# A change to a kernel

A Trainium2 kernel in raw Bass. Each change is traced through the code before it is run; then its result is given, and at the end why.

## The inputs

From the reference program:

~~~python
kernel_name = 'mk_gnn_resnorm_d4_gnn_r32_7d5563'
~~~

The reference program's inputs, by name, type and shape:

~~~text
x: float32 [128, 512]
src: int32 [4096]
dst: int32 [4096]
edge_attr_64: float32 [4096, 64]
L0_gnn_Wq: float32 [512, 512]
L0_gnn_bq: float32 [512]
L0_gnn_Wk: float32 [512, 512]
L0_gnn_bk: float32 [512]
L0_gnn_Wv: float32 [512, 512]
L0_gnn_bv: float32 [512]
L0_gnn_Wo: float32 [512, 512]
L0_gnn_bo: float32 [512]
L0_gnn_W1: float32 [512, 1024]
L0_gnn_b1: float32 [1024]
L0_gnn_W2: float32 [1024, 512]
L0_gnn_b2: float32 [512]
L0_gnn_g1: float32 [512]
L0_gnn_be1: float32 [512]
L0_gnn_g2: float32 [512]
L0_gnn_be2: float32 [512]
L1_gnn_W1: float32 [1088, 512]
L1_gnn_b1: float32 [512]
L1_gnn_W2: float32 [512, 512]
L1_gnn_b2: float32 [512]
L1_gnn_W3: float32 [1024, 512]
L1_gnn_b3: float32 [512]
L1_gnn_W4: float32 [512, 512]
L1_gnn_b4: float32 [512]
L1_gnn_gamma: float32 [512]
L1_gnn_beta: float32 [512]
L2_gnn_W1: float32 [512, 128]
L2_gnn_b1: float32 [128]
L2_gnn_W2: float32 [128, 512]
L2_gnn_b2: float32 [512]
L3_gnn_W_self: float32 [512, 512]
L3_gnn_W_neigh: float32 [512, 512]
L3_gnn_bias: float32 [512]
L3_gnn_gamma: float32 [512]
L3_gnn_beta: float32 [512]
~~~

## The kernel

This version passes the check below. Parts that the changes do not touch are left out, as marked.

~~~python
import concourse.bass as bass
from concourse import mybir
from contextlib import ExitStack
F32 = mybir.dt.float32
F32R = mybir.dt.float32r
BF16 = mybir.dt.bfloat16
I32 = mybir.dt.int32
ALU = mybir.AluOpType
ACT = mybir.ActivationFunctionType
AX = mybir.AxisListType
P = 128
N = 128
D = 512
KC = D // P
E = 4096
ET = E // P
EDIM = 64
HEADS = 8
HEAD = D // HEADS
FF = 2 * D
FC = FF // P
HID2 = 128
EPS = 1e-5
GT = 4
GE = GT * P
G = E // GE
LAG2 = 2
LAG3 = 4
HALF = KC * GE
TINY = 2.0 ** -63
ROWS = ["L0_gnn_bv", "L0_gnn_bo", "L0_gnn_g1", "L0_gnn_be1", "L0_gnn_b2", "L0_gnn_g2", "L0_gnn_be2",
        "L1_gnn_b2", "L1_gnn_b4", "L1_gnn_gamma", "L1_gnn_beta", "L2_gnn_b2",
        "L3_gnn_bias", "L3_gnn_gamma", "L3_gnn_beta"]
COLS = [("L0_gnn_bq", KC), ("L0_gnn_bk", KC), ("L0_gnn_b1", FC), ("L1_gnn_b1", KC), ("L1_gnn_b3", KC)]
def gnn_kernel(nc, a, out):
    ctx = ExitStack()
    with ctx:
        def sb(name, shape, dt=F32):
            return ctx.enter_context(nc.sbuf_tensor(name, shape, dt))
        def sem(name):
            return ctx.enter_context(nc.semaphore(name))
        Z = sb("Z", [P, 2, 2 * HALF])
        T = sb("T", [P, 2 * HALF])
        Dg = sb("Dg", [P, GT, N], F32R)
# ... lines 45 to 50 left out
        xs = sb("xs", [P, D])
        xT = sb("xT", [P, KC, N])
        xw = sb("xw", [P, D])
        y = sb("y", [P, D])
        iota_row = sb("iota_row", [P, P])
        iota_col = sb("iota_col", [P, 1])
        ident = sb("ident", [P, P])
        dcol = sb("dcol", [P, ET], I32)
# ... lines 59 to 68 left out
        tiny = sb("tiny", [P, 1])
        small_n = sb("small_n", [P, 2, N])
        Z0, Z1 = Z[:, 0, :], Z[:, 1, :]
        def chunks(v, k):
            return v.rearrange("p (c n) -> p c n", c=k)
        def stage(*tensors):
            with ExitStack() as st:
                made = []
                for name, words, dt in tensors:
                    t = st.enter_context(nc.sbuf_tensor(name, [P, words], dt))
                    made.append(t[:, :])
            return [t for t, (name, _, _) in zip(made, tensors) if not name.startswith("pad")]
        W = KC * D
# ... lines 82 to 84 left out
        Hhi, Hlo, Mhi, Mlo, W2hi, W2lo, Ahi, Alo, Bhi, Blo, ST, DT, EAT = stage(
            ("Hhi", 2 * W, F32R),
            ("Hlo", 2 * W, F32R),
            ("Mhi", W, F32R), ("Mlo", W, F32R),
            ("W2hi", W, F32R), ("W2lo", W, F32R),
            ("Ahi", D, F32R), ("Alo", D, F32R), ("Bhi", D, F32R), ("Blo", D, F32R),
            ("ST", E, F32R), ("DT", E, F32R),
            ("EAT", E, F32R))
        WsT, WnT, tail, WsR, WnR, W4, G1, G2, W3 = stage(
            ("WsT", W, F32), ("WnT", W, F32), ("tail", 2 * W, F32), ("pad1", 5 * W, F32),
            ("WsR", W, F32), ("WnR", W, F32), ("W4", W, F32), ("G1", D, F32), ("G2", D, F32),
            ("pad2", 2 * D, F32), ("W3", 2 * W, F32))
        stage_bytes = ctx.enter_context(nc.sbuf_tensor("stages", [P, 15 * W], F32))
        Wq, Wk, Wv, Wo, W4, WsR, WnR, WsT, WnT, G1 = (chunks(w, KC) for w in (Wq, Wk, Wv, Wo, W4, WsR, WnR, WsT, WnT, G1))
        W2hi, W2lo = chunks(W2hi, KC), chunks(W2lo, KC)
        W3 = chunks(W3, 2 * KC)
        Hhi, Hlo = (h.rearrange("p (a k n) -> p a k n", a=2, k=KC) for h in (Hhi, Hlo))
        Mhi, Mlo = chunks(Mhi, GT), chunks(Mlo, GT)
# ... lines 103 to 115 left out
        ffT = chunks(MB[:, 2 * D:4 * D], FC)
        xb = MA[:, D:2 * D]
        xb_late = tail[:, 7 * D:8 * D]
        Wc_raw = y
        idrow = [idrow0[0:1, :], T[0:1, :].bitcast(I32)]
        rowvec8 = chunks(rowvec8[0:1, :], 8)
        rowvec = sb("rowvec", [1, 2, D])
        ux = tail[:, 0:D]
        zu = tail[:, D:2 * D]
        tu = tail[:, 2 * D:3 * D]
        uT = chunks(tail[:, 3 * D:4 * D], KC)
        aggT = chunks(tail[:, 4 * D:5 * D], KC)
        agg_sb = tail[:, 5 * D:6 * D]
        r1g = tail[:, 6 * D + HID2:6 * D + 2 * HID2]
        p1g = tail[:, 6 * D + 2 * HID2:6 * D + 3 * HID2]
        nmT = chunks(tail[:, 7 * D:8 * D], KC)
        bank = [ctx.enter_context(nc.psum_tensor(f"bank{i}", [P, D], F32)) for i in range(8)]
        AGG, ST1, ST2 = bank[0], [bank[1], bank[2], bank[7]], bank[3:7]
        def quarter(b, j):
            return b[:, P * j:P * (j + 1)]
        col = {}
        at = 0
# ... lines 138 to 143 left out
        S = {}
        for name in ("x_in ids_in vecs_in ea_in wq_in wk_in wv_in wo_in f1_in f2_in w1ab_in wc_in w2_in w3_in w4_in g_in ws_in wn_in b1g_in "
                     "out_stored consts ident_ready x_transposed xT_ready cols_done cols_ready q_done k_done v_done "
                     "qk_ready v_ready onehot_bf ct_done ct_read scores_done scores_read s_centred exp_done attn_ready ao_done ao_ready wo_done "
                     "stat_ready rstd_ready nx_ready nT_done nT_ready f1_done ff_ready f2_done "
                     "ids_row bc_ready st_ready ea_hi ea_split ea_T ea_Tready w2_hi w2_split c_split ab_done ab_ready "
                     "graphT_ready graphT_done graph_ready deg_ready dinv_ready "
                     "z1_done z1_read z2_done z2_read sig1 sig2 log1 log2 tanh1 tanh2 h_mul h_hi h_lo m_mul m_hi m_lo m_lo_last m_oh agg_done st1_all "
                     "ux_done ux_ready agg_ready aggT_done aggT_ready u_done zu_ready u_act u_ready o_done "
                     "g0_done g0_ready g1_done g1_ready g2_done g2_ready g3_done nm_done nm_ready l3_done wt_done wt_ready y_final "
                     "dve_chain act_chain pool_chain").split():
            S[name] = sem(name)
        row_in = [sem(f"row_in{i}") for i in range(10)]
        row_out = sem("row_out")
        block = ctx.enter_context(nc.Block())
        def w_view(w):
            return w.rearrange("(c p) n -> p c n", p=P)
        def hop(eng, name):
            n = [0]
            def link(ins):
                n[0] += 1
                ins.then_inc(S[name], 1)
                eng.wait_ge(S[name], n[0])
            return link
        def z1(g):
            return chunks(Z[:, g % 2, 0:HALF], KC)
        def z2(g):
            return chunks(Z[:, g % 2, HALF:], GT)
        def units(g, j=0):
            return KC * g + j + (KC if g else 0)
        T1, T2 = chunks(T[:, 0:HALF], KC), chunks(T[:, HALF:], GT)
        @block.sync
        def _(sp):
            sp.dma_start(xs[:, :], a["x"]).then_inc(S["x_in"], 16)
            sp.dma_start(dcol[:, :], a["dst"].rearrange("(p t) -> p t", p=P)).then_inc(S["ids_in"], 16)
            sp.dma_start(Wq, w_view(a["L0_gnn_Wq"])).then_inc(S["wq_in"], 16)
            sp.wait_ge(S["vecs_in"], 16 * len(COLS))
            sp.dma_start(Wk, w_view(a["L0_gnn_Wk"])).then_inc(S["wk_in"], 16)
            sp.dma_start(ea_raw, a["edge_attr_64"].rearrange("(p t) n -> p t n", p=P)).then_inc(S["ea_in"], 16)
            sp.dma_start(Wv, w_view(a["L0_gnn_Wv"])).then_inc(S["wv_in"], 16)
            sp.dma_start(Wo, w_view(a["L0_gnn_Wo"])).then_inc(S["wo_in"], 16)
            sp.wait_ge(S["bc_ready"], 2)
            sp.dma_start(F1, w_view(a["L0_gnn_W1"])).then_inc(S["f1_in"], 16)
            sp.wait_ge(S["st_ready"], 2)
            sp.dma_start(W1ab, w_view(a["L1_gnn_W1"][0:2 * D, :])).then_inc(S["w1ab_in"], 16)
            sp.wait_ge(S["ea_split"], 1)
            sp.dma_start(W2raw, w_view(a["L1_gnn_W2"])).then_inc(S["w2_in"], 16)
            sp.wait_ge(S["ea_T"], 8)
            sp.dma_start(F2, w_view(a["L0_gnn_W2"])).then_inc(S["f2_in"], 16)
            for i in range(8, 15):
                if i >= 10:
                    sp.wait_ge(row_out, i - 1)
                sp.dma_start(rowvec[0:1, i % 2, :], a[ROWS[i]].rearrange("(o n) -> o n", o=1)).then_inc(row_in[8 + i % 2], 16)
            sp.wait_ge(S["z1_done"], units(G))
            sp.dma_start(W3, w_view(a["L1_gnn_W3"])).then_inc(S["w3_in"], 16)
            sp.dma_start(W4, w_view(a["L1_gnn_W4"])).then_inc(S["w4_in"], 16)
            sp.dma_start(G1, w_view(a["L2_gnn_W1"])).then_inc(S["g_in"], 16)
            sp.dma_start(G2, a["L2_gnn_W2"]).then_inc(S["g_in"], 16)
            sp.dma_start(WsR, w_view(a["L3_gnn_W_self"])).then_inc(S["ws_in"], 16)
            sp.dma_start(WnR, w_view(a["L3_gnn_W_neigh"])).then_inc(S["wn_in"], 16)
            sp.wait_ge(S["y_final"], 1)
            sp.dma_start(out, y[:, :]).then_inc(S["out_stored"], 16)
            sp.wait_ge(S["out_stored"], 16)
        @block.gpsimd
        def _(pool):
            chain = hop(pool, "pool_chain")
            pool.iota(iota_row[:, :], pattern=[[1, P]], base=0, channel_multiplier=0,
                      allow_small_or_imprecise_dtypes=True).then_inc(S["consts"], 1)
            pool.iota(iota_col[:, :], pattern=[[0, 1]], base=0, channel_multiplier=1,
                      allow_small_or_imprecise_dtypes=True).then_inc(S["consts"], 1)
            pool.memset(mhalf[:, :], -0.5).then_inc(S["consts"], 1)
            pool.wait_ge(S["consts"], 3)
            def row(i):
                if i < 8:
                    pool.wait_ge(row_in[i], 16)
                    src = rowvec8[:, i, :]
                else:
                    pool.wait_ge(row_in[8 + i % 2], 16 * (i // 2 - 3))
                    src = rowvec[0:1, i % 2, :]
                pool.partition_broadcast(rows[:, slot[ROWS[i]], :], src).then_inc(row_out, 1)
            def inverse_root(k, src, dst, ready, signal):
                pool.wait_ge(ready, k)
                pool.tensor_tensor(dst, src, mhalf[:, :], ALU.pow).then_inc(signal, 1)
            norms = [0]
            def norm():
                norms[0] += 1
                inverse_root(norms[0], mv[:, 1:2], rstd[:, :], S["stat_ready"], S["rstd_ready"])
            pool.wait_ge(S["ids_row"], 32)
            pool.partition_broadcast(src_bc, idrow[0]).then_inc(S["bc_ready"], 1)
            pool.partition_broadcast(dst_bc, idrow[1]).then_inc(S["bc_ready"], 1)
            row(0)
            pool.wait_ge(S["ea_hi"], 1)
            pool.tensor_tensor(EAs[:, :, EDIM:], ea_raw, EAs[:, :, 0:EDIM], ALU.subtract).then_inc(S["ea_split"], 1)
            for i in range(1, 8):
                row(i)
            inverse_root(1, small[:, 1:2], small[:, 2:3], S["deg_ready"], S["dinv_ready"])
            norm()
            pool.wait_ge(S["w2_hi"], 1)
            pool.tensor_tensor(W2lo[:, :, :], W2raw, W2hi.bitcast(F32), ALU.subtract).then_inc(S["w2_split"], 1)
            norm()
            norm()
            pool.wait_ge(S["nx_ready"], 3)
            for i in range(8, 15):
                row(i)
            def low(dst, z, high, signal):
                pool.tensor_tensor(dst, z, high.bitcast(F32), ALU.subtract).then_inc(signal, 1)
            for s in range(G + LAG2):
                if 1 <= s < G:
                    for h in range(2):
                        pool.wait_ge(S["h_hi"], 2 * s + h + 1)
                        e = slice(GE // 2 * h, GE // 2 * (h + 1))
                        low(Hlo[:, s % 2, :, e], z1(s)[:, :, e], Hhi[:, s % 2, :, e], S["h_lo"])
                if s >= LAG2:
                    g = s - LAG2
                    for h in range(1 if g == G - 1 else 2):
                        pool.wait_ge(S["m_hi"], 2 * g + h + 1)
                        t = slice(GT // 2 * h, GT // 2 * (h + 1))
                        low(Mlo[:, t, :], z2(g)[:, t, :], Mhi[:, t, :], S["m_lo"])
            for _ in range(5):
                norm()
        @block.scalar
        def _(act):
            act.dma_start(scol[:, :], a["src"].rearrange("(p t) -> p t", p=P)).then_inc(S["ids_in"], 16)
            act.dma_start(idrow[1], a["dst"].rearrange("(o n) -> o n", o=1)).then_inc(S["ids_row"], 16)
            act.dma_start(idrow[0], a["src"].rearrange("(o n) -> o n", o=1)).then_inc(S["ids_row"], 16)
            for name, k in COLS:
# ... lines 270 to 275 left out
            def bias_out(dst, src, name, j, func=ACT.Identity):
                return act.activation(dst, src, func, bias=cols[:, col[name] + j:col[name] + j + 1])
# ... lines 278 to 300 left out
            act.wait_ge(S["w2_in"], 16)
            act.activation(W2hi[:, :, :], W2raw, ACT.Copy).then_inc(S["w2_hi"], 1)
            def mish(g1, g2):
                t2 = T1 if g2 == G - 1 else T2
                if g1 is not None:
                    act.wait_ge(S["z1_read"], units(g1 + 1))
                    if g1 >= 1:
                        act.wait_ge(S["h_mul"], 2 * g1)
                    act.activation(T1, z1(g1), ACT.Sigmoid, scale=-1.0).then_inc(S["sig1"], 1)
                if g2 is not None:
                    for h in range(2):
                        act.wait_ge(S["z2_read"], GT * g2 + 2 * (h + 1))
                        if g2 == G - 1:
                            act.wait_ge(S["h_mul"], 2 * G)
                        elif g2 >= 1:
                            act.wait_ge(S["m_mul"], 2 * g2)
                        t = slice(2 * h, 2 * (h + 1))
                        act.activation(t2[:, t, :], z2(g2)[:, t, :], ACT.Sigmoid, scale=-1.0).then_inc(S["sig2"], 1)
                if g1 is not None:
                    act.wait_ge(S["sig1"], g1 + 2)
                    act.activation(T1, T1, ACT.Ln, bias=tiny[:, 0:1]).then_inc(S["log1"], 1)
                if g2 is not None:
                    act.wait_ge(S["sig2"], 2 * (g2 + 1))
                    act.activation(t2, t2, ACT.Ln, bias=tiny[:, 0:1]).then_inc(S["log2"], 1)
                act.preload_act_table_set("sigmoid_and_others")
                if g1 is not None:
                    act.wait_ge(S["log1"], g1 + 2)
                    for h in range(2):
                        e = slice(GE // 2 * h, GE // 2 * (h + 1))
                        act.activation(T1[:, :, e], T1[:, :, e], ACT.Tanh, scale=-1.0).then_inc(S["tanh1"], 1)
                if g2 is not None:
                    act.wait_ge(S["log2"], g2 + 1)
                    for h in range(2):
                        t = slice(2 * h, 2 * (h + 1))
                        act.activation(t2[:, t, :], t2[:, t, :], ACT.Tanh, scale=-1.0).then_inc(S["tanh2"], 1)
            for h in range(2):
                e = slice(GE // 2 * h, GE // 2 * (h + 1))
                act.wait_ge(S["z1_read"], KC * (h + 1))
                act.activation(T1[:, :, e], z1(0)[:, :, e], ACT.Sigmoid, scale=-1.0).then_inc(S["sig1"], 1)
                act.wait_ge(S["sig1"], h + 1)
                act.activation(T1[:, :, e], T1[:, :, e], ACT.Ln, bias=tiny[:, 0:1]).then_inc(S["log1"], 1)
                act.preload_act_table_set("sigmoid_and_others")
                act.wait_ge(S["log1"], h + 1)
                act.activation(T1[:, :, e], T1[:, :, e], ACT.Tanh, scale=-1.0).then_inc(S["tanh1"], 1)
            for g in range(1, G - 1):
                mish(g, g - LAG2 if g >= LAG2 else None)
            mish(G - 1, None)
            for g in range(G - 1 - LAG2, G):
                mish(None, g)
            act.wait_ge(S["zu_ready"], 1)
            act.activation(tu, zu, ACT.Sigmoid, scale=-1.0).then_inc(S["act_chain"], 1)
            act.wait_ge(S["act_chain"], 1)
            act.activation(tu, tu, ACT.Ln, bias=tiny[:, 0:1]).then_inc(S["act_chain"], 1)
            act.wait_ge(S["act_chain"], 2)
            act.activation(tu, tu, ACT.Tanh, scale=-1.0).then_inc(S["u_act"], 1)
        @block.tensor
        def _(pe):
            mm = nc.tensor.matmul
            def transpose4(dst, src, signal):
                for c in range(KC):
                    last = nc.tensor.transpose(quarter(dst, c), src[:, P * c:P * (c + 1)], ident[:, :])
                last.then_inc(signal, 1)
            def nodes_by(dst, lhs, rhs, signal, parts=KC):
                for c in range(parts):
                    last = mm(dst[:, :], lhs[:, c, :], rhs[:, c, :], start=c == 0, stop=c == parts - 1)
                last.then_inc(signal, 1)
            def features_by(dst, j0, js, w, rhs, parts, signal, c0=0):
                for j in js:
                    for c in range(parts):
                        last = mm(quarter(dst, j - j0), w[:, c0 + c, P * j:P * (j + 1)], rhs[:, c, :], start=c == 0, stop=c == parts - 1)
                last.then_inc(signal, 1)
            pe.wait_ge(S["ident_ready"], 1)
            pe.wait_ge(S["x_in"], 16)
            transpose4(bank[1], xs, S["x_transposed"])
            pe.wait_ge(S["vecs_in"], 16 * len(COLS))
            nc.tensor.transpose(bank[7][:, 0:24], vecs[:, :], ident[0:24, 0:24]).then_inc(S["cols_done"], 1)
            pe.wait_ge(S["xT_ready"], 1)
            pe.wait_ge(S["wq_in"], 16)
# ... lines 379 to 393 left out
            def edge_transposes(lo, hi):
                for q in range(lo, hi):
                    if q >= 2:
                        pe.wait_ge(S["ea_Tready"], q - 1)
                    for k in range(4):
                        last = nc.tensor.transpose(quarter(bank[5 + q % 2], k), EAs[:, 4 * q + k, :], ident[:, :])
                    last.then_inc(S["ea_T"], 1)
# ... lines 401 to 432 left out
            pe.wait_ge(S["ab_ready"], 2)
            pe.wait_ge(S["c_split"], 1)
            pe.wait_ge(S["w2_split"], 1)
            def first_layer(g):
                halves = 2 if g == 0 else 1
                width = GE // halves
                for i in range(halves * KC):
                    half, j = i // KC, i % KC
                    edges = slice(GE * g + width * half, GE * g + width * (half + 1))
                    u = units(g) + i
                    if u >= 3:
                        pe.wait_ge(S["z1_read"], u - 2)
                    f = slice(P * j, P * (j + 1))
                    terms = [(Chi, EAT), (Clo, EAT), (Ahi, ST), (Alo, ST), (Bhi, DT), (Blo, DT)]
                    for k, (w, x) in enumerate(terms):
                        if u == 0 and w is Bhi:
                            pe.wait_ge(S["ab_ready"], 4)
                        last = mm(ST1[u % 3][:, 0:width], w[:, f], x[:, edges], start=k == 0, stop=k == len(terms) - 1)
                    last.then_inc(S["z1_done"], 1)
            def second_layer(g, h):
                pe.wait_ge(S["h_lo"], 2 * g + h + 1)
                hh, hl = Hhi[:, g % 2], Hlo[:, g % 2]
                for t in (2 * h, 2 * h + 1):
                    if g >= 1:
                        pe.wait_ge(S["z2_read"], GT * (g - 1) + t + 1)
                    e = slice(P * t, P * (t + 1))
                    for c in range(KC):
                        for i, (x, w) in enumerate([(hh, W2hi), (hh, W2lo), (hl, W2hi)]):
                            last = mm(ST2[t][:, :], x[:, c, e], w[:, c, :], start=c == 0 and i == 0, stop=c == KC - 1 and i == 2)
                    last.then_inc(S["z2_done"], 1)
            def sum_messages(g):
                pe.wait_ge(S["m_oh"], g + 1)
                for t in range(GT):
                    pe.wait_ge(S["m_lo"], 2 * g + (1 if t < GT // 2 or g == G - 1 else 2))
                    if g == G - 1 and t == GT // 2:
                        pe.wait_ge(S["m_lo_last"], 1)
                    mm(AGG[:, :], Dg[:, t, :], Mhi[:, t, :], start=g == 0 and t == 0, stop=False)
                    last = mm(AGG[:, :], Dg[:, t, :], Mlo[:, t, :], start=False, stop=g == G - 1 and t == GT - 1)
                last.then_inc(S["agg_done"], 1)
            def turn(q):
                w = WsR if q < KC else WnR
                if q >= 2:
                    pe.wait_ge(S["wt_ready"], q - 1)
                for k in range(KC):
                    last = nc.tensor.transpose(quarter(bank[3 + q % 2], k), w[:, k, P * (q % KC):P * (q % KC + 1)], ident[:, :])
                last.then_inc(S["wt_done"], 1)
            for s in range(G + LAG2):
                if s < G:
                    first_layer(s)
                if s >= LAG2:
                    second_layer(s - LAG2, 0)
                    if LAG3 <= s <= G:
                        sum_messages(s - LAG3)
                    second_layer(s - LAG2, 1)
            sum_messages(G - 3)
            pe.wait_ge(S["w3_in"], 16)
            pe.wait_ge(S["z1_read"], units(G))
            features_by(bank[7], 0, range(KC), W3, xT, KC, S["ux_done"])
            sum_messages(G - 2)
            pe.wait_ge(S["ws_in"], 16)
            pe.wait_ge(S["wn_in"], 16)
            pe.wait_ge(S["z2_read"], GT * G)
            for q in range(2 * KC):
                turn(q)
            sum_messages(G - 1)
            pe.wait_ge(S["agg_ready"], 1)
            transpose4(bank[1], agg_sb, S["aggT_done"])
            pe.wait_ge(S["aggT_ready"], 1)
            features_by(bank[2], 0, range(KC), W3, aggT, KC, S["u_done"], c0=KC)
            pe.wait_ge(S["u_ready"], 1)
            pe.wait_ge(S["w4_in"], 16)
            nodes_by(bank[5], uT, W4, S["o_done"])
            pe.wait_ge(S["nx_ready"], 5)
            for j in range(KC):
                last = mm(quarter(bank[1], j), xs[:, P * j:P * (j + 1)], Ahat[:, :], start=True, stop=True)
            last.then_inc(S["g0_done"], 1)
            pe.wait_ge(S["g0_ready"], 1)
            pe.wait_ge(S["g_in"], 32)
            for c in range(KC):
                last = mm(bank[3][:, 0:HID2], xT[:, c, :], G1[:, c, :], start=c == 0, stop=c == KC - 1)
            last.then_inc(S["g1_done"], 1)
            pe.wait_ge(S["g1_ready"], 1)
            mm(bank[4][:, 0:N], r1g, Ahat[:, :], start=True, stop=True).then_inc(S["g2_done"], 1)
            pe.wait_ge(S["g2_ready"], 1)
            mm(bank[5][:, :], p1g, G2, start=True, stop=True).then_inc(S["g3_done"], 1)
# ... lines 518 to 530 left out
        def _(dve):
# ... lines 532 to 534 left out
            def norm(src, dst):
                norms[0] += 1
                chain(v.bn_stats(stats[:, :], src))
                chain(v.bn_aggr(mv[:, :], stats[:, :]))
                v.tensor_scalar(mv[:, 1:2], mv[:, 1:2], EPS, None, ALU.add).then_inc(S["stat_ready"], 1)
                dve.wait_ge(S["rstd_ready"], norms[0])
                return v.tensor_scalar(dst, src, mv[:, 0:1], rstd[:, 0:1], ALU.subtract, ALU.mult)
            def norm_gain(src, dst, gain, plus):
                norms[0] += 1
                chain(v.bn_stats(stats[:, :], src))
                chain(v.bn_aggr(mv[:, :], stats[:, :]))
                v.tensor_scalar(mv[:, 1:2], mv[:, 1:2], EPS, None, ALU.add).then_inc(S["stat_ready"], 1)
                chain(v.scalar_tensor_tensor(out=src, in0=src, scalar=mv[:, 0:1], in1=gain, op0=ALU.subtract, op1=ALU.mult))
                dve.wait_ge(S["rstd_ready"], norms[0])
                return v.scalar_tensor_tensor(out=dst, in0=src, scalar=rstd[:, 0:1], in1=plus, op0=ALU.mult, op1=ALU.add)
            def r(name):
                return rows[:, slot[name], :]
# ... lines 552 to 560 left out
            def node_hot(one, ids):
                v.tensor_scalar(one[:, :].rearrange("n (t p) -> n t p", p=P), ids.rearrange("n (p t) -> n t p", p=P),
                                iota_col[:, 0:1], None, ALU.is_equal).then_inc(S["st_ready"], 1)
# ... lines 564 to 627 left out
            def z1_out(g, j):
                dve.wait_ge(S["z1_done"], units(g, j) + 1)
                if j == 0 and g >= 2:
                    dve.wait_ge(S["h_lo"], 2 * (g - 1))
                c = col["L1_gnn_b1"] + j
                v.tensor_scalar(z1(g)[:, j, :], ST1[units(g, j) % 3][:, :], cols[:, c:c + 1], None, ALU.add).then_inc(S["z1_read"], 1)
            def z1_out_half(h, j):
                u = KC * h + j
                dve.wait_ge(S["z1_done"], u + 1)
                c = col["L1_gnn_b1"] + j
                v.tensor_scalar(z1(0)[:, j, GE // 2 * h:GE // 2 * (h + 1)], ST1[u % 3][:, 0:GE // 2], cols[:, c:c + 1], None,
                                ALU.add).then_inc(S["z1_read"], 1)
            def z2_out(g, t):
                dve.wait_ge(S["z2_done"], GT * g + t + 1)
                if t == 0 and g >= 2:
                    dve.wait_ge(S["m_lo"], 2 * (g - 1))
                v.tensor_tensor(z2(g)[:, t, :], ST2[t][:, :], r("L1_gnn_b2"), ALU.add).then_inc(S["z2_read"], 1)
            def h_product(g, h):
                e = slice(GE // 2 * h, GE // 2 * (h + 1))
                dve.wait_ge(S["tanh1"], 2 * g + h + 1)
                v.tensor_tensor(z1(g)[:, :, e], z1(g)[:, :, e], T1[:, :, e], ALU.mult).then_inc(S["h_mul"], 1)
            def h_high(g, h):
                e = slice(GE // 2 * h, GE // 2 * (h + 1))
                dve.wait_ge(S["h_mul"], 2 * g + h + 1)
                if g >= 2:
                    dve.wait_ge(S["z2_done"], GT * (g - 1))
                v.tensor_copy(Hhi[:, g % 2, :, e], z1(g)[:, :, e]).then_inc(S["h_hi"], 1)
                if g == 0:
                    dve.wait_ge(S["h_hi"], h + 1)
                    v.tensor_tensor(Hlo[:, 0, :, e], z1(0)[:, :, e], Hhi[:, 0, :, e].bitcast(F32), ALU.subtract).then_inc(S["h_lo"], 1)
            def m_product(g, h):
                t = slice(2 * h, 2 * (h + 1))
                dve.wait_ge(S["tanh2"], 2 * g + h + 1)
                v.tensor_tensor(z2(g)[:, t, :], z2(g)[:, t, :], (T1 if g == G - 1 else T2)[:, t, :], ALU.mult).then_inc(S["m_mul"], 1)
            def one_hot(g):
                if g >= 1:
                    dve.wait_ge(S["agg_done"], g)
                v.tensor_tensor(Dg[:, :, :], dcol[:, GT * g:GT * (g + 1)].unsqueeze(2).to_broadcast([P, GT, N]),
                                iota_row[:, :].unsqueeze(1).to_broadcast([P, GT, N]), ALU.is_equal).then_inc(S["m_oh"], 1)
            def m_high(g, h):
                t = slice(2 * h, 2 * (h + 1))
                dve.wait_ge(S["m_mul"], 2 * g + h + 1)
                v.tensor_copy(Mhi[:, t, :], z2(g)[:, t, :]).then_inc(S["m_hi"], 1)
                if g == G - 1 and h == 1:
                    dve.wait_ge(S["m_hi"], 2 * g + h + 1)
                    v.tensor_tensor(Mlo[:, t, :], z2(g)[:, t, :], Mhi[:, t, :].bitcast(F32), ALU.subtract).then_inc(S["m_lo_last"], 1)
            for s in range(G + LAG2 + 1):
                gh, g2, gm = s - 1, s - LAG2, s - 1 - LAG2
                if s == 0:
                    for i in range(2 * KC):
                        z1_out_half(i // KC, i % KC)
                elif s < G:
                    for j in range(KC):
                        z1_out(s, j)
                late = s >= G
                if 0 <= gh < G:
                    h_product(gh, 0)
                    h_high(gh, 0)
                if 0 <= g2 < G:
                    z2_out(g2, 0)
                if 0 <= gh < G:
                    h_product(gh, 1)
                    h_high(gh, 1)
                if 0 <= g2 < G:
                    z2_out(g2, 1)
                    if late:
                        z2_out(g2, 2)
                        z2_out(g2, 3)
                if gm >= 0:
                    if gm == G - 1:
                        for q in range(2 * KC):
                            dve.wait_ge(S["wt_done"], q + 1)
                            if q == 0:
                                dve.wait_ge(S["z2_done"], GT * G)
                            v.tensor_copy((WsT if q < KC else WnT)[:, q % KC, :], bank[3 + q % 2][:, :]).then_inc(S["wt_ready"], 1)
                        one_hot(gm)
                    m_product(gm, 0)
                if 0 <= g2 < G and not late:
                    z2_out(g2, 2)
                if gm == G - 1:
                    m_high(gm, 0)
                if gm >= 0:
                    m_product(gm, 1)
                if 0 <= g2 < G and not late:
                    z2_out(g2, 3)
                if gm >= 0:
                    if gm < G - 1:
                        one_hot(gm)
                        m_high(gm, 0)
                    m_high(gm, 1)
            dve.wait_ge(S["ux_done"], 1)
            c = col["L1_gnn_b3"]
            v.tensor_tensor(chunks(ux, KC), bank[7][:, :].rearrange("p (j n) -> p j n", j=KC),
                            cols[:, c:c + KC].unsqueeze(2).to_broadcast([P, KC, N]), ALU.add).then_inc(S["ux_ready"], 1)
            dve.wait_ge(row_out, 15)
            chain(v.tensor_tensor(xw[:, :], xs[:, :], r("L1_gnn_b4"), ALU.add))
            chain(v.tensor_tensor(xb_late, xs[:, :], r("L1_gnn_beta"), ALU.add))
            dve.wait_ge(S["agg_done"], G)
            v.tensor_copy(agg_sb, AGG[:, :]).then_inc(S["agg_ready"], 1)
            dve.wait_ge(S["aggT_done"], 1)
            v.tensor_copy(aggT.rearrange("p c n -> p (c n)"), bank[1][:, :]).then_inc(S["aggT_ready"], 1)
            dve.wait_ge(S["u_done"], 1)
            dve.wait_ge(S["ux_ready"], 1)
            v.tensor_tensor(zu, bank[2][:, :], ux, ALU.add).then_inc(S["zu_ready"], 1)
            dve.wait_ge(S["u_act"], 1)
            v.tensor_tensor(uT.rearrange("p c n -> p (c n)"), zu, tu, ALU.mult).then_inc(S["u_ready"], 1)
            dve.wait_ge(S["o_done"], 1)
            chain(v.tensor_tensor(y[:, :], bank[5][:, :], xw[:, :], ALU.add))
            chain(norm_gain(y[:, :], y[:, :], r("L1_gnn_gamma"), xb_late))
            norm(y[:, :], xs[:, :]).then_inc(S["nx_ready"], 2)
            dve.wait_ge(S["g0_done"], 1)
            v.tensor_copy(xT[:, :, :].rearrange("p c n -> p (c n)"), bank[1][:, :]).then_inc(S["g0_ready"], 1)
# ... lines 740 to 760 left out
def kernel(**inputs):
# ... lines 762 to 767 left out
    for name, value in inputs.items():
        v = np.ascontiguousarray(value)
        arrays[f"in_{name}"] = v
        args[name] = nc.dram_tensor(f"in_{name}", v.shape, mb.dt.from_np(v.dtype), kind="ExternalInput").ap()
    out = nc.dram_tensor("out_0", (N, D), F32, kind="ExternalOutput").ap()
# ... lines 773 to 776 left out
~~~

## The check

Each version is built for the chip and then run in the instruction-level simulator with its race detector on. The run must end, and the outputs must be finite and agree with the reference within bounds. A version can fail by a data race, a semaphore race, a deadlock, NaN or inf, wrong values, a read of memory that it has not written, or a refusal by the build. The simulator fills memory that was never written with NaN and refuses most reads of bytes that still belong to an earlier tile. The race detector takes semaphore waits and drains, with what follows from them, as order. Queue order serves between TensorE's matmuls and transposes, except in the row-tile case below; on another engine it does not order a compute instruction's write after an earlier compute instruction's read, whatever the distance. It also counts as data races, when nothing orders them, two engines on one PSUM bank and 32-partition quadrant, reads included; two matmuls from different row tiles of one tiling mode into one bank and quadrant; and two Pool instructions in which different Q7 cores both read or both write the same 16 partitions, the cores being counted from each operand's start partition. A wait on an engine's compute instruction covers its earlier compute instructions. Most reads of SBUF or PSUM bytes last written under another tensor's name are refused, padding included.

## Change 1, to the kernel above

~~~diff
--- before.py
+++ after.py
@@ -28,6 +28,7 @@
 LAG3 = 4
 HALF = KC * GE
 TINY = 2.0 ** -63
+TOP = 11.0
 ROWS = ["L0_gnn_bv", "L0_gnn_bo", "L0_gnn_g1", "L0_gnn_be1", "L0_gnn_b2", "L0_gnn_g2", "L0_gnn_be2",
         "L1_gnn_b2", "L1_gnn_b4", "L1_gnn_gamma", "L1_gnn_beta", "L2_gnn_b2",
         "L3_gnn_bias", "L3_gnn_gamma", "L3_gnn_beta"]
@@ -116,6 +117,8 @@
         ffT = chunks(MB[:, 2 * D:4 * D], FC)
         xb = MA[:, D:2 * D]
         xb_late = tail[:, 7 * D:8 * D]
+        Dg6, Dg7 = chunks(y[:, :], GT), chunks(xw[:, :], GT)
+        den = [tail[:, 2 * D:3 * D], tail[:, 3 * D:4 * D]]
         Wc_raw = y
         idrow = [idrow0[0:1, :], T[0:1, :].bitcast(I32)]
         rowvec8 = chunks(rowvec8[0:1, :], 8)
@@ -131,6 +134,7 @@
         nmT = chunks(tail[:, 7 * D:8 * D], KC)
         bank = [ctx.enter_context(nc.psum_tensor(f"bank{i}", [P, D], F32)) for i in range(8)]
         AGG, ST1, ST2 = bank[0], [bank[1], bank[2], bank[7]], bank[3:7]
+        TURN = (bank[3], bank[4], bank[6], bank[0])
         def quarter(b, j):
             return b[:, P * j:P * (j + 1)]
         col = {}
@@ -148,7 +152,7 @@
                      "stat_ready rstd_ready nx_ready nT_done nT_ready f1_done ff_ready f2_done "
                      "ids_row bc_ready st_ready ea_hi ea_split ea_T ea_Tready w2_hi w2_split c_split ab_done ab_ready "
                      "graphT_ready graphT_done graph_ready deg_ready dinv_ready "
-                     "z1_done z1_read z2_done z2_read sig1 sig2 log1 log2 tanh1 tanh2 h_mul h_hi h_lo m_mul m_hi m_lo m_lo_last m_oh agg_done st1_all "
+                     "z1_done z1_read z2_done z2_read sig1 sig2 log1 log2 tanh1 tanh2 h_mul h_hi h_lo m_mul m_hi m_lo m_oh oh_late e_exp e_top e_q e_den e_inv e_zq e_zq_last m_exp agg_done st1_all "
                      "ux_done ux_ready agg_ready aggT_done aggT_ready u_done zu_ready u_act u_ready o_done "
                      "g0_done g0_ready g1_done g1_ready g2_done g2_ready g3_done nm_done nm_ready l3_done wt_done wt_ready y_final "
                      "dve_chain act_chain pool_chain").split():
@@ -255,10 +259,15 @@
                         low(Hlo[:, s % 2, :, e], z1(s)[:, :, e], Hhi[:, s % 2, :, e], S["h_lo"])
                 if s >= LAG2:
                     g = s - LAG2
-                    for h in range(1 if g == G - 1 else 2):
+                    if g >= G - 2:
+                        continue
+                    for h in range(2):
                         pool.wait_ge(S["m_hi"], 2 * g + h + 1)
                         t = slice(GT // 2 * h, GT // 2 * (h + 1))
                         low(Mlo[:, t, :], z2(g)[:, t, :], Mhi[:, t, :], S["m_lo"])
+            for t in range(GT - 1):
+                pool.wait_ge(S["e_q"], t + 1)
+                pool.tensor_tensor(z2(G - 1)[:, t, :], z2(G - 1)[:, t, :], T2[:, t, :], ALU.mult).then_inc(S["e_zq"], 1)
             for _ in range(5):
                 norm()
         @block.scalar
@@ -301,7 +310,6 @@
             act.wait_ge(S["w2_in"], 16)
             act.activation(W2hi[:, :, :], W2raw, ACT.Copy).then_inc(S["w2_hi"], 1)
             def mish(g1, g2):
-                t2 = T1 if g2 == G - 1 else T2
                 if g1 is not None:
                     act.wait_ge(S["z1_read"], units(g1 + 1))
                     if g1 >= 1:
@@ -310,18 +318,16 @@
                 if g2 is not None:
                     for h in range(2):
                         act.wait_ge(S["z2_read"], GT * g2 + 2 * (h + 1))
-                        if g2 == G - 1:
-                            act.wait_ge(S["h_mul"], 2 * G)
-                        elif g2 >= 1:
+                        if g2 >= 1:
                             act.wait_ge(S["m_mul"], 2 * g2)
                         t = slice(2 * h, 2 * (h + 1))
-                        act.activation(t2[:, t, :], z2(g2)[:, t, :], ACT.Sigmoid, scale=-1.0).then_inc(S["sig2"], 1)
+                        act.activation(T2[:, t, :], z2(g2)[:, t, :], ACT.Sigmoid, scale=-1.0).then_inc(S["sig2"], 1)
                 if g1 is not None:
                     act.wait_ge(S["sig1"], g1 + 2)
                     act.activation(T1, T1, ACT.Ln, bias=tiny[:, 0:1]).then_inc(S["log1"], 1)
                 if g2 is not None:
                     act.wait_ge(S["sig2"], 2 * (g2 + 1))
-                    act.activation(t2, t2, ACT.Ln, bias=tiny[:, 0:1]).then_inc(S["log2"], 1)
+                    act.activation(T2, T2, ACT.Ln, bias=tiny[:, 0:1]).then_inc(S["log2"], 1)
                 act.preload_act_table_set("sigmoid_and_others")
                 if g1 is not None:
                     act.wait_ge(S["log1"], g1 + 2)
@@ -332,7 +338,7 @@
                     act.wait_ge(S["log2"], g2 + 1)
                     for h in range(2):
                         t = slice(2 * h, 2 * (h + 1))
-                        act.activation(t2[:, t, :], t2[:, t, :], ACT.Tanh, scale=-1.0).then_inc(S["tanh2"], 1)
+                        act.activation(T2[:, t, :], T2[:, t, :], ACT.Tanh, scale=-1.0).then_inc(S["tanh2"], 1)
             for h in range(2):
                 e = slice(GE // 2 * h, GE // 2 * (h + 1))
                 act.wait_ge(S["z1_read"], KC * (h + 1))
@@ -345,14 +351,32 @@
             for g in range(1, G - 1):
                 mish(g, g - LAG2 if g >= LAG2 else None)
             mish(G - 1, None)
-            for g in range(G - 1 - LAG2, G):
-                mish(None, g)
+            mish(None, G - 3)
+            for h in range(2):
+                act.wait_ge(S["z2_read"], GT * (G - 2) + 2 * (h + 1))
+                act.wait_ge(S["h_mul"], 2 * G)
+                t = slice(2 * h, 2 * (h + 1))
+                act.activation(T1[:, t, :], z2(G - 2)[:, t, :], ACT.Sigmoid, scale=-1.0).then_inc(S["sig2"], 1)
+            act.wait_ge(S["sig2"], 2 * (G - 1))
+            act.activation(T1, T1, ACT.Ln, bias=tiny[:, 0:1]).then_inc(S["log2"], 1)
+            act.preload_act_table_set("exp_and_others")
+            def last_exp(t):
+                act.wait_ge(S["e_top"], t + 1)
+                act.activation(T2[:, t, :], T2[:, t, :], ACT.Exp).then_inc(S["e_exp"], 1)
+            last_exp(0)
+            act.wait_ge(S["log2"], G - 1)
+            for h in range(2):
+                t = slice(2 * h, 2 * (h + 1))
+                act.activation(T1[:, t, :], T1[:, t, :], ACT.Tanh, scale=-1.0).then_inc(S["tanh2"], 1)
+                last_exp(h + 1)
+            last_exp(3)
             act.wait_ge(S["zu_ready"], 1)
-            act.activation(tu, zu, ACT.Sigmoid, scale=-1.0).then_inc(S["act_chain"], 1)
-            act.wait_ge(S["act_chain"], 1)
-            act.activation(tu, tu, ACT.Ln, bias=tiny[:, 0:1]).then_inc(S["act_chain"], 1)
-            act.wait_ge(S["act_chain"], 2)
-            act.activation(tu, tu, ACT.Tanh, scale=-1.0).then_inc(S["u_act"], 1)
+            act.activation(tu, tu, ACT.Exp).then_inc(S["u_act"], 1)
+            for q in range(2 * KC):
+                if q == 0:
+                    act.wait_ge(S["z2_done"], GT * G)
+                act.wait_ge(S["wt_done"], q + 1)
+                act.activation((WsT if q < KC else WnT)[:, q % KC, :], TURN[q % 4][:, :], ACT.Copy).then_inc(S["wt_ready"], 1)
         @block.tensor
         def _(pe):
             mm = nc.tensor.matmul
@@ -369,6 +393,10 @@
                     for c in range(parts):
                         last = mm(quarter(dst, j - j0), w[:, c0 + c, P * j:P * (j + 1)], rhs[:, c, :], start=c == 0, stop=c == parts - 1)
                 last.then_inc(signal, 1)
+            def keep_warm(n, b):
+                idle = ident[:, :].bitcast(BF16)
+                for _ in range(n):
+                    mm(b[:, :], idle[:, 0:P], idle.unsqueeze(1).to_broadcast([P, 2, 2 * P]), start=True, stop=True)
             pe.wait_ge(S["ident_ready"], 1)
             pe.wait_ge(S["x_in"], 16)
             transpose4(bank[1], xs, S["x_transposed"])
@@ -433,10 +461,10 @@
             pe.wait_ge(S["ab_ready"], 2)
             pe.wait_ge(S["c_split"], 1)
             pe.wait_ge(S["w2_split"], 1)
-            def first_layer(g):
+            def first_layer(g, lo=0, hi=None):
                 halves = 2 if g == 0 else 1
                 width = GE // halves
-                for i in range(halves * KC):
+                for i in range(lo, halves * KC if hi is None else hi):
                     half, j = i // KC, i % KC
                     edges = slice(GE * g + width * half, GE * g + width * (half + 1))
                     u = units(g) + i
@@ -463,51 +491,70 @@
             def sum_messages(g):
                 pe.wait_ge(S["m_oh"], g + 1)
                 for t in range(GT):
-                    pe.wait_ge(S["m_lo"], 2 * g + (1 if t < GT // 2 or g == G - 1 else 2))
-                    if g == G - 1 and t == GT // 2:
-                        pe.wait_ge(S["m_lo_last"], 1)
+                    pe.wait_ge(S["m_lo"], 2 * g + (1 if t < GT // 2 else 2))
                     mm(AGG[:, :], Dg[:, t, :], Mhi[:, t, :], start=g == 0 and t == 0, stop=False)
-                    last = mm(AGG[:, :], Dg[:, t, :], Mlo[:, t, :], start=False, stop=g == G - 1 and t == GT - 1)
+                    last = mm(AGG[:, :], Dg[:, t, :], Mlo[:, t, :], start=False, stop=False)
                 last.then_inc(S["agg_done"], 1)
+            def sum_late(g, t):
+                return mm(AGG[:, :], (Dg6 if g == G - 2 else Dg7)[:, t, :], z2(g)[:, t, :], start=False, stop=g == G - 1 and t == GT - 1)
             def turn(q):
                 w = WsR if q < KC else WnR
-                if q >= 2:
-                    pe.wait_ge(S["wt_ready"], q - 1)
+                if q >= 4:
+                    pe.wait_ge(S["wt_ready"], q - 3)
                 for k in range(KC):
-                    last = nc.tensor.transpose(quarter(bank[3 + q % 2], k), w[:, k, P * (q % KC):P * (q % KC + 1)], ident[:, :])
+                    last = nc.tensor.transpose(quarter(TURN[q % 4], k), w[:, k, P * (q % KC):P * (q % KC + 1)], ident[:, :])
                 last.then_inc(S["wt_done"], 1)
-            for s in range(G + LAG2):
+            first_layer(0)
+            first_layer(1)
+            first_layer(2, 0, 1)
+            second_layer(0, 0)
+            first_layer(2, 1, 2)
+            second_layer(0, 1)
+            first_layer(2, 2, KC)
+            for s in range(LAG2 + 1, G + LAG2):
                 if s < G:
                     first_layer(s)
-                if s >= LAG2:
-                    second_layer(s - LAG2, 0)
-                    if LAG3 <= s <= G:
-                        sum_messages(s - LAG3)
-                    second_layer(s - LAG2, 1)
+                second_layer(s - LAG2, 0)
+                if LAG3 <= s <= G:
+                    sum_messages(s - LAG3)
+                second_layer(s - LAG2, 1)
             sum_messages(G - 3)
             pe.wait_ge(S["w3_in"], 16)
             pe.wait_ge(S["z1_read"], units(G))
-            features_by(bank[7], 0, range(KC), W3, xT, KC, S["ux_done"])
-            sum_messages(G - 2)
-            pe.wait_ge(S["ws_in"], 16)
-            pe.wait_ge(S["wn_in"], 16)
-            pe.wait_ge(S["z2_read"], GT * G)
-            for q in range(2 * KC):
-                turn(q)
-            sum_messages(G - 1)
+            features_by(bank[7], 0, (0, 1), W3, xT, KC, S["ux_done"])
+            pe.wait_ge(S["oh_late"], 2)
+            for t in range(GT):
+                pe.wait_ge(S["m_mul"], 2 * (G - 2) + (1 if t < GT // 2 else 2))
+                sum_late(G - 2, t)
+            for t in range(GT):
+                pe.wait_ge(S["m_exp"], t + 1)
+                last = sum_late(G - 1, t)
+            last.then_inc(S["agg_done"], 1)
+            features_by(bank[7], 0, (2,), W3, xT, KC, S["ux_done"])
             pe.wait_ge(S["agg_ready"], 1)
             transpose4(bank[1], agg_sb, S["aggT_done"])
+            features_by(bank[7], 0, (3,), W3, xT, KC, S["ux_done"])
             pe.wait_ge(S["aggT_ready"], 1)
             features_by(bank[2], 0, range(KC), W3, aggT, KC, S["u_done"], c0=KC)
+            pe.wait_ge(S["ws_in"], 16)
+            pe.wait_ge(S["z2_read"], GT * G)
+            for q in range(KC):
+                turn(q)
+            keep_warm(12, bank[7])
             pe.wait_ge(S["u_ready"], 1)
             pe.wait_ge(S["w4_in"], 16)
             nodes_by(bank[5], uT, W4, S["o_done"])
+            pe.wait_ge(S["wn_in"], 16)
+            for q in range(KC, 2 * KC):
+                turn(q)
+            keep_warm(12, bank[7])
             pe.wait_ge(S["nx_ready"], 5)
             for j in range(KC):
                 last = mm(quarter(bank[1], j), xs[:, P * j:P * (j + 1)], Ahat[:, :], start=True, stop=True)
             last.then_inc(S["g0_done"], 1)
             pe.wait_ge(S["g0_ready"], 1)
             pe.wait_ge(S["g_in"], 32)
+            pe.wait_ge(S["wt_ready"], 2 * KC)
             for c in range(KC):
                 last = mm(bank[3][:, 0:HID2], xT[:, c, :], G1[:, c, :], start=c == 0, stop=c == KC - 1)
             last.then_inc(S["g1_done"], 1)
@@ -658,79 +705,127 @@
             def m_product(g, h):
                 t = slice(2 * h, 2 * (h + 1))
                 dve.wait_ge(S["tanh2"], 2 * g + h + 1)
-                v.tensor_tensor(z2(g)[:, t, :], z2(g)[:, t, :], (T1 if g == G - 1 else T2)[:, t, :], ALU.mult).then_inc(S["m_mul"], 1)
+                v.tensor_tensor(z2(g)[:, t, :], z2(g)[:, t, :], (T1 if g == G - 2 else T2)[:, t, :], ALU.mult).then_inc(S["m_mul"], 1)
             def one_hot(g):
-                if g >= 1:
+                if 1 <= g < G - 2:
                     dve.wait_ge(S["agg_done"], g)
-                v.tensor_tensor(Dg[:, :, :], dcol[:, GT * g:GT * (g + 1)].unsqueeze(2).to_broadcast([P, GT, N]),
-                                iota_row[:, :].unsqueeze(1).to_broadcast([P, GT, N]), ALU.is_equal).then_inc(S["m_oh"], 1)
+                dst, signal = {G - 2: (Dg6, S["oh_late"]), G - 1: (Dg7, S["oh_late"])}.get(g, (Dg[:, :, :], S["m_oh"]))
+                v.tensor_tensor(dst, dcol[:, GT * g:GT * (g + 1)].unsqueeze(2).to_broadcast([P, GT, N]),
+                                iota_row[:, :].unsqueeze(1).to_broadcast([P, GT, N]), ALU.is_equal).then_inc(signal, 1)
             def m_high(g, h):
                 t = slice(2 * h, 2 * (h + 1))
                 dve.wait_ge(S["m_mul"], 2 * g + h + 1)
                 v.tensor_copy(Mhi[:, t, :], z2(g)[:, t, :]).then_inc(S["m_hi"], 1)
-                if g == G - 1 and h == 1:
-                    dve.wait_ge(S["m_hi"], 2 * g + h + 1)
-                    v.tensor_tensor(Mlo[:, t, :], z2(g)[:, t, :], Mhi[:, t, :].bitcast(F32), ALU.subtract).then_inc(S["m_lo_last"], 1)
-            for s in range(G + LAG2 + 1):
+            def h_out(g, h):
+                h_product(g, h)
+                h_high(g, h)
+            for i in range(2 * KC):
+                z1_out_half(i // KC, i % KC)
+            for j in range(3):
+                z1_out(1, j)
+            h_out(0, 0)
+            z1_out(1, 3)
+            h_out(0, 1)
+            z1_out(2, 0)
+            z2_out(0, 0)
+            z2_out(0, 1)
+            z1_out(2, 1)
+            z2_out(0, 2)
+            z2_out(0, 3)
+            z1_out(2, 2)
+            h_out(1, 0)
+            z1_out(2, 3)
+            h_out(1, 1)
+            for s in range(LAG2 + 1, G):
                 gh, g2, gm = s - 1, s - LAG2, s - 1 - LAG2
-                if s == 0:
-                    for i in range(2 * KC):
-                        z1_out_half(i // KC, i % KC)
-                elif s < G:
-                    for j in range(KC):
-                        z1_out(s, j)
-                late = s >= G
-                if 0 <= gh < G:
-                    h_product(gh, 0)
-                    h_high(gh, 0)
-                if 0 <= g2 < G:
-                    z2_out(g2, 0)
-                if 0 <= gh < G:
-                    h_product(gh, 1)
-                    h_high(gh, 1)
-                if 0 <= g2 < G:
-                    z2_out(g2, 1)
-                    if late:
-                        z2_out(g2, 2)
-                        z2_out(g2, 3)
-                if gm >= 0:
-                    if gm == G - 1:
-                        for q in range(2 * KC):
-                            dve.wait_ge(S["wt_done"], q + 1)
-                            if q == 0:
-                                dve.wait_ge(S["z2_done"], GT * G)
-                            v.tensor_copy((WsT if q < KC else WnT)[:, q % KC, :], bank[3 + q % 2][:, :]).then_inc(S["wt_ready"], 1)
-                        one_hot(gm)
-                    m_product(gm, 0)
-                if 0 <= g2 < G and not late:
-                    z2_out(g2, 2)
-                if gm == G - 1:
-                    m_high(gm, 0)
-                if gm >= 0:
-                    m_product(gm, 1)
-                if 0 <= g2 < G and not late:
-                    z2_out(g2, 3)
-                if gm >= 0:
-                    if gm < G - 1:
-                        one_hot(gm)
-                        m_high(gm, 0)
-                    m_high(gm, 1)
-            dve.wait_ge(S["ux_done"], 1)
+                for j in range(KC):
+                    z1_out(s, j)
+                h_out(gh, 0)
+                z2_out(g2, 0)
+                h_out(gh, 1)
+                z2_out(g2, 1)
+                m_product(gm, 0)
+                z2_out(g2, 2)
+                m_product(gm, 1)
+                z2_out(g2, 3)
+                one_hot(gm)
+                m_high(gm, 0)
+                m_high(gm, 1)
+            h_out(G - 1, 0)
+            z2_out(G - 2, 0)
+            h_out(G - 1, 1)
+            for t in range(1, GT):
+                z2_out(G - 2, t)
+            m_product(G - 3, 0)
+            m_product(G - 3, 1)
+            one_hot(G - 3)
+            m_high(G - 3, 0)
+            m_high(G - 3, 1)
+            one_hot(G - 2)
+            one_hot(G - 1)
+            def last_out(t):
+                z2_out(G - 1, t)
+                dve.wait_ge(S["z2_read"], GT * (G - 1) + t + 1)
+                if t == 0:
+                    dve.wait_ge(S["m_mul"], 2 * (G - 2))
+                v.tensor_scalar(T2[:, t, :], z2(G - 1)[:, t, :], TOP, None, ALU.min).then_inc(S["e_top"], 1)
+            last_out(0)
+            last_out(1)
+            def last_tiles(*tiles):
+                for t in tiles:
+                    dve.wait_ge(S["e_exp"], t + 1)
+                    v.scalar_tensor_tensor(out=T2[:, t, :], in0=T2[:, t, :], scalar=2.0, in1=T2[:, t, :],
+                                           op0=ALU.add, op1=ALU.mult).then_inc(S["e_q"], 1)
+                for t in tiles:
+                    dve.wait_ge(S["e_q"], t + 1)
+                    if t >= 2:
+                        dve.wait_ge(S["m_exp"], t - 1)
+                    v.tensor_scalar(den[t % 2], T2[:, t, :], 2.0, None, ALU.add).then_inc(S["e_den"], 1)
+                    if t == GT - 1:
+                        v.tensor_tensor(z2(G - 1)[:, t, :], z2(G - 1)[:, t, :], T2[:, t, :], ALU.mult).then_inc(S["e_zq_last"], 1)
+                for t in tiles:
+                    dve.wait_ge(S["e_den"], t + 1)
+                    v.reciprocal(den[t % 2], den[t % 2]).then_inc(S["e_inv"], 1)
+            def last_quotients(*tiles):
+                for t in tiles:
+                    dve.wait_ge(S["e_inv"], t + 1)
+                    if t < GT - 1:
+                        dve.wait_ge(S["e_zq"], t + 1)
+                    else:
+                        dve.wait_ge(S["e_zq_last"], 1)
+                    v.tensor_tensor(z2(G - 1)[:, t, :], z2(G - 1)[:, t, :], den[t % 2], ALU.mult).then_inc(S["m_exp"], 1)
+            dve.wait_ge(S["z2_done"], GT * (G - 1))
+            last_tiles(0, 1)
+            last_out(2)
+            m_product(G - 2, 0)
+            m_product(G - 2, 1)
+            last_quotients(0, 1)
+            last_out(3)
+            last_tiles(2)
+            last_tiles(3)
+            last_quotients(2, 3)
+            dve.wait_ge(S["agg_done"], G - 1)
+            v.tensor_copy(agg_sb, AGG[:, :]).then_inc(S["agg_ready"], 1)
+            dve.wait_ge(row_out, 15)
+            chain(v.tensor_tensor(xw[:, :], xs[:, :], r("L1_gnn_b4"), ALU.add))
+            dve.wait_ge(S["aggT_done"], 1)
+            v.tensor_copy(aggT.rearrange("p c n -> p (c n)"), bank[1][:, :]).then_inc(S["aggT_ready"], 1)
+            dve.wait_ge(S["ux_done"], 3)
             c = col["L1_gnn_b3"]
             v.tensor_tensor(chunks(ux, KC), bank[7][:, :].rearrange("p (j n) -> p j n", j=KC),
                             cols[:, c:c + KC].unsqueeze(2).to_broadcast([P, KC, N]), ALU.add).then_inc(S["ux_ready"], 1)
-            dve.wait_ge(row_out, 15)
-            chain(v.tensor_tensor(xw[:, :], xs[:, :], r("L1_gnn_b4"), ALU.add))
             chain(v.tensor_tensor(xb_late, xs[:, :], r("L1_gnn_beta"), ALU.add))
-            dve.wait_ge(S["agg_done"], G)
-            v.tensor_copy(agg_sb, AGG[:, :]).then_inc(S["agg_ready"], 1)
-            dve.wait_ge(S["aggT_done"], 1)
-            v.tensor_copy(aggT.rearrange("p c n -> p (c n)"), bank[1][:, :]).then_inc(S["aggT_ready"], 1)
             dve.wait_ge(S["u_done"], 1)
             dve.wait_ge(S["ux_ready"], 1)
-            v.tensor_tensor(zu, bank[2][:, :], ux, ALU.add).then_inc(S["zu_ready"], 1)
+            chain(v.tensor_tensor(zu, bank[2][:, :], ux, ALU.add))
+            v.tensor_scalar(tu, zu, TOP, None, ALU.min).then_inc(S["zu_ready"], 1)
             dve.wait_ge(S["u_act"], 1)
-            v.tensor_tensor(uT.rearrange("p c n -> p (c n)"), zu, tu, ALU.mult).then_inc(S["u_ready"], 1)
+            uTf = uT.rearrange("p c n -> p (c n)")
+            chain(v.scalar_tensor_tensor(out=tu, in0=tu, scalar=2.0, in1=tu, op0=ALU.add, op1=ALU.mult))
+            v.tensor_tensor(uTf, zu, tu, ALU.mult)
+            chain(v.tensor_scalar(tu, tu, 2.0, None, ALU.add))
+            chain(v.reciprocal(tu, tu))
+            v.tensor_tensor(uTf, uTf, tu, ALU.mult).then_inc(S["u_ready"], 1)
             dve.wait_ge(S["o_done"], 1)
             chain(v.tensor_tensor(y[:, :], bank[5][:, :], xw[:, :], ALU.add))
             chain(norm_gain(y[:, :], y[:, :], r("L1_gnn_gamma"), xb_late))
~~~

### Trace

1. Diff in order.
 - TOP is added. Dg6/Dg7 are views of y/xw, den is tail words 2D:4D, and TURN is banks 3, 4, 6, 0.
 - Semaphores: m_lo_last goes; oh_late, e_* and m_exp come.
 - Pool: Mlo work stops after g=5; three z2(7)*T2 products are added.
 - ACT: g=6 uses T1, g=7 uses Exp on T2 tiles, u uses Exp on tu, and ACT now drains TURN into WsT/WnT.
 - PE: keep_warm on bank 7, a reordered prologue, fp32 sum_late, ux in three pieces, turns moved.
 - DVE: unrolled schedule, last_out/last_tiles/last_quotients, agg copy before ux, and a new u formula ending in uTf.

2. Prologue counts. units(1)=8 and units(2)=12. PE unit 12 needs z1_read 10. DVE issues 8 halves plus z1_out(1,0..2), giving 11, before h_out(0,0). PE second_layer(0,0) needs h_lo 1, which h_high(0,0) gives. Unit 13 needs 11, unit 14 needs 12 and unit 15 needs 13; DVE reads unit 11, then unit 12 at z1_out(2,0), then unit 13 at z1_out(2,1). ACT mish(1) needs z1_read 12 and h_mul 2, both reached before h_out(1,0) waits for tanh1 3. No cycle.

3. Middle, s=4. PE runs first_layer(4), second_layer(2,0), sum_messages(0), second_layer(2,1). sum_messages(0) needs m_oh 1 and m_lo 1, 2, fed by DVE at s=3 and Pool. one_hot(1) waits for agg_done 1. At the end, sum_messages(4) runs at s=8 and frees one_hot(5). Pool at s=7 handles g=5, m_hi 11 and 12. agg_done totals 6 from sum_messages plus 1, and DVE waits for G-1=7. That matches.

4. Last groups on ACT. log2 gets 6 from mish and 1 more, and the wait is 7. sig2 reaches 14, waited as 2*(G-1)=14. last_exp(0) needs e_top 1, which depends on z2_done 29, m_lo 12 and m_mul 12, all behind earlier work. last_exp(2) needs last_out(2), which follows last_tiles(0,1), which needs e_exp 1, 2; these are issued before it. last_exp(3) follows tanh2 14, so m_product(6,1) is not blocked. No deadlock.

5. den in the stage area. With W=4D, Hlo covers 8D..16D and tail covers the same bytes. tail 2D:4D lies in Hlo parity 0, last read by second_layer(6). DVE waits `z2_done, GT * (G - 1)` = 28 before last_tiles. Reuse of den for t=2, 3 waits for m_exp 1, 2. agg_sb (5D:6D, parity 1) is written after agg_done 7, behind second_layer(7) on PE. These close.

6. Do Pool and DVE collide on z2(7)? Pool's product for t waits for e_q t+1; the DVE min that read the tile was finished through e_top and e_exp. The quotient waits for e_zq t+1, and for t=3 e_zq_last. Pool and DVE only both read T2. T2's min-write waits for m_mul 12, so m_product(5) has read it. T1 for g=6 waits for h_mul 16. Closed.

7. Dg6 and Dg7. Both are written by DVE before oh_late 2, and PE waits for 2. sum_late uses fp32 on both sides, legal. xw is overwritten after agg_done 7, y after o_done. Closed.

8. ux pieces. PE increments ux_done three times: js (0,1), (2,), (3,). DVE waits for 3 and then reads all of bank 7: `v.tensor_tensor(chunks(ux, KC), bank[7][:, :]...).then_inc(S["ux_ready"], 1)`.

9. Turns. q=0..3 use banks 3, 4, 6, 0. z2_read 32 frees 3, 4 and 6, and agg_ready frees 0. q=4..7 wait for wt_ready 1..4. ACT drains them after z2_done 32, which frees Hhi for WsT/WnT. g1 into bank 3 waits for wt_ready 8. Closed.

10. keep_warm(12, bank[7]), first call. Who orders its writes to bank 7 behind the DVE read of step 8? PE's sequence is: wait aggT_ready 1; features_by bank 2 (u_done); wait ws_in; wait z2_read 32; turn 0..3, which have no wait at all since q<4; then twelve matmuls into bank 7. The wait on `u_ready`, which would imply the ux read, comes after them. aggT_ready is incremented by the DVE copy issued before the ux add, so it does not cover the add. ux_ready is waited on only by DVE. Nothing orders the read against these writes: same bank, all four quadrants, two engines. The Trainium skill's PSUM page says a TensorE write with a VectorE read in one bank and quadrant collides and is not arbitrated. Turn time is only timing, not order. This is an open data race. The second keep_warm call follows u_ready and is covered.

11. The u formula on DVE. `v.tensor_tensor(uTf, zu, tu, ALU.mult)` reads tu with no increment; the next instruction, `chain(v.tensor_scalar(tu, tu, 2.0, None, ALU.add))`, writes tu. The chain wait stands after the writer, so no wait stands between. The check's rule does not let queue order place a write after an earlier read on this engine, so this too is an unordered pair. The last uTf multiply is behind the chain waits, which cover the uTf write.

12. Other hazards. keep_warm's operand is ident seen as bf16: 256 columns, broadcast to 512, finite halves, one bank; legal. With Exp capped at 11, q is about e^22, finite, and den is at least 2. For z at or below 11 the ratio q/(q+2) is tanh(softplus), and above that it is 1 to fp32. Values look sound.

13. Ranking. The bank 7 read against keep_warm (step 10) comes first; the tu write after read (step 11) is a second unordered pair. Both stand by missing edges, whatever the timing. No deadlock, refusal or wrong arithmetic was found ahead of them. The forecast is a data race.

Verdict before the run: it fails with a data race (chance of passing: 4 in 100).

### Result

The version failed with a data race.

~~~text
PsumBankConflict: PSUM bank conflict (core 0): PE WRITE(bank7) and the earlier DVE READ(bank7) both use PSUM bank 7, partitions 0-31, and nothing orders them: the earlier instruction is DVE instruction #215 and engine PE is only synchronized with DVE instructions through #214.
Prior Instruction I-2056 : DVE TensorTensor wait:S[ux_done]>=3 out=[dt.float32@tail_set:[[4096, 128], [1, 512]]] in=[dt.float32@bank7_set:[[512, 128], [1, 512]], dt.float32@cols_set+20:[[24, 128], [1, 4], [0, 128]]] op=AluOpType.add  update:S[ux_ready]++1
Current Instruction I-1510 :  PE Matmult out=[dt.float32@bank7_set:[[512, 128], [1, 512]]] in=[dt.bfloat16@ident_set:[[256, 128], [0, 2], [1, 256]], dt.bfloat16@ident_set:[[256, 128], [1, 128]]] start_tensor_calc=True stop_tensor_calc=True tile_size=(128, 128) tile_position=(0, 0) 
~~~

## Trying a fix

Step 10 found this: DVE #215 is the `ux` add reading bank 7, while PE, synchronized only through #214, writes `keep_warm` there. A `ux_ready` wait before the first call supplies the edge. Step 11's unchained `tu` read is unordered too and is chained.

~~~diff
--- before.py
+++ after.py
@@ -541,4 +541,5 @@
             for q in range(KC):
                 turn(q)
+            pe.wait_ge(S["ux_ready"], 1)
             keep_warm(12, bank[7])
             pe.wait_ge(S["u_ready"], 1)
@@ -823,5 +824,5 @@
             uTf = uT.rearrange("p c n -> p (c n)")
             chain(v.scalar_tensor_tensor(out=tu, in0=tu, scalar=2.0, in1=tu, op0=ALU.add, op1=ALU.mult))
-            v.tensor_tensor(uTf, zu, tu, ALU.mult)
+            chain(v.tensor_tensor(uTf, zu, tu, ALU.mult))
             chain(v.tensor_scalar(tu, tu, 2.0, None, ALU.add))
             chain(v.reciprocal(tu, tu))
~~~

The PE wait completes because all three `ux_done` increments precede it in PE order and `ux_ready` needs nothing from a later PE instruction, so no cycle arises. The chained multiply orders its read of `tu` before the overwrite, and the helper counts its own links, so later chain waits stay consistent. The remaining risk is an overlap in the reused `tail`, `y` or `xw` bytes against a left-out line. A pass is likely. Chance of passing: 87 in 100.

The patched version passed the check.

The pass confirms that PE needed an edge behind the bank 7 read. The `ux_ready` wait supplies it and cures the fault; the patched version was not run on a chip. The first fillers can no longer overlap that read. The wait could also stand before `turn(0)`. The check's stated rule asks for an order at the `chain` hunk, but no message shows it.

## Why change 1 failed

The check counts two engines on one PSUM bank and quadrant as a race unless waits order them, reads included, and the Trainium skill's PSUM page has the same rule. Before the change no printed line wrote bank 7 between the ux sums and the wait on `u_ready`, which covers their read. The change put the first `keep_warm(12, bank[7])` between them, with no wait that covers the read.

On a chip the missing order is real: an overlap would raise `PSUM_COLLISION` and corrupt the read, and a matmul landing first would overwrite ux's sums. Whether the timing meets it is not run.

The trace in hindsight. The forecast of a data race was right, and step 10 decided it by the real cause.

Step 11's finding follows from the check's rule, since no wait stands between the read of `tu` and its overwrite on DVE. The message names only the bank 7 pair, and the passing patch mended both.

The counts recomputed in steps 3 to 5 hold: `agg_done` 7, `sig2` 14, `log2` 7, `den` in Hlo parity 0. The patched version's pass also bears out steps 2 to 4 on deadlock and step 12 on values.

To carry over. When filler matmuls are added to keep TensorE busy, treat them as real PSUM writes: find the last access, read or write, by every other engine to the chosen bank in the quadrants that the filler writes, and a wait, placed before the filler, that covers that access.
